# A change to a kernel

A Trainium2 kernel in raw Bass. Each change is traced through the code before it is run; then its result is given, and at the end why.

## The inputs

From the reference program:

~~~python
kernel_name = 'mk_lm_tower_d2_tok_ids768_r4_8aaa90'
~~~

The reference program's inputs, by name, type and shape:

~~~text
x: int32 [8, 512]
L0_tok_wte: float32 [50257, 192]
L0_tok_W_proj: float32 [512, 192]
L0_tok_ln_w: float32 [192]
L0_tok_ln_b: float32 [192]
L0_tok_W_val: float32 [512, 192]
L0_tok_W_out: float32 [192, 512]
L0_tok_trace0: float32 [8, 64, 64]
L0_attn_W_qkv: float32 [192, 576]
L0_attn_W_proj: float32 [192, 192]
L0_attn_b_proj: float32 [192]
L0_attn_proj_mat: float32 [44, 16]
L0_ffn_phi: float32 [192, 64, 1]
L0_ffn_scale: float32 [1]
L0_ffn_w1: float32 [64, 192, 768]
L0_ffn_b1: float32 [64, 768]
L0_ffn_w2: float32 [64, 768, 192]
L0_ffn_b2: float32 [64, 192]
L1_attn_w_qkv: float32 [192, 576]
L1_attn_b_qkv: float32 [576]
L1_attn_w_proj: float32 [192, 192]
L1_attn_b_proj: float32 [192]
L1_ffn_ln1_g: float32 [192]
L1_ffn_ln1_b: float32 [192]
L1_ffn_qkv_w: float32 [192, 576]
L1_ffn_qkv_b: float32 [576]
L1_ffn_proj_w: float32 [192, 192]
L1_ffn_proj_b: float32 [192]
L1_ffn_ln2_g: float32 [192]
L1_ffn_ln2_b: float32 [192]
L1_ffn_gate_w: float32 [192, 8]
L1_ffn_w1: float32 [8, 192, 768]
L1_ffn_b1: float32 [8, 768]
L1_ffn_w2: float32 [8, 768, 192]
L1_ffn_b2: float32 [8, 192]
~~~

## The kernel

This version passes the check below. Parts that the changes do not touch are left out, as marked.

~~~python
import concourse.bass as bass
from concourse import mybir
F32 = mybir.dt.float32
BF16 = mybir.dt.bfloat16
I32 = mybir.dt.int32
U32 = mybir.dt.uint32
ALU = mybir.AluOpType
ACT = mybir.ActivationFunctionType
AX = mybir.AxisListType
RED = bass.bass_isa.ReduceOp
P = 128
B, S, D = 8, 512, 192
T = S // P
NT = B * T
DC = 96
NC = D // DC
TH, TD = 8, 64
NH, HD = 12, 16
NG, HG = 3, 4
NF = 44
NE, HID = 64, 768
NX = 8
KH = HID // P
# ... lines 24 to 30 stand in the diff
E_AT = R_AT + 8 * SLOT
END = 207872
class Cut:
    def __init__(self, arena, at, end):
        self.arena, self.at, self.end = arena, at, end
    def __call__(self, parts, shape, dt=F32):
        n = 1
        for s in shape:
# ... lines 39 to 41 left out
        assert self.at + size <= self.end, (self.at, size, self.end)
        ap = self.arena[0:parts, self.at // 4:(self.at + size) // 4]
        self.at += size
# ... lines 45 to 54 left out
class Link:
    def __init__(self, eng, sem, base=0):
        self.eng, self.sem, self.base, self.n = eng, sem, base, 0
    def __call__(self, ins):
        self.n += 1
        ins.then_inc(self.sem, 1)
        self.eng.wait_ge(self.sem, self.base + self.n)
class Semaphores:
    def __init__(self):
        self.held = []
    def new(self, nc, name):
        self.held.append(nc.alloc_semaphore(name))
# ... lines 67 to 70 left out
        runs = []
# ... lines 72 to 78 left out
            def _(pool):
                for a, b in runs:
                    pool.sem_clear(range(a, b))
# ... lines 82 to 85 left out
class Signal:
    def __init__(self, nc, name, per=1, credit=0):
        self.sem, self.per, self.credit = SEMS.new(nc, name), per, credit
    def start(self, eng):
        if self.credit:
            eng.sem_inc(self.sem, self.credit)
    def wait(self, eng, b, k):
        eng.wait_ge(self.sem, b * self.per + (k + self.credit))
# ... lines 94 to 103 left out
def setup(nc, m, io):
    m.arena_t = nc.alloc_sbuf_tensor("arena", [P, END // 4], F32)
    m.arena = m.arena_t.ap()
    m.ps = nc.alloc_psum_tensor("ps", [P, 8, 512], F32).ap()
    c = Cut(m.arena, C_AT, R_AT)
    m.H = Cut(m.arena, H_AT, X_AT)(P, [B, T, D])
    m.X = Cut(m.arena, X_AT, C_AT)(P, [B, T, D])
    m.ident = c(P, [P])
# ... lines 112 to 118 left out
    m.one = c(P, [1])
    m.sc = c(P, [32])
    m.small = c
    slot = lambda off, parts, n: m.arena[0:parts, R_AT // 4:E_AT // 4].rearrange(
# ... lines 123 to 129 stand in the diff
    e = Cut(m.arena, E_AT, END)
    QT = e(DC, [NC, B, T, P + 1])
    QN = [e(P, [T, D]) for _ in range(2)]
    TS = [e(P, [2, D]) for _ in range(2)]
    QTs = [e(DC, [NC, T, P + 1]) for _ in range(2)]
    w = Cut(m.arena, R_AT + 4 * SLOT, E_AT)
# ... lines 136 to 143 left out
    ps = m.ps
    sem = lambda name: SEMS.new(nc, name)
    s_idx, s_w, s_const, s_rows, s_tok = sem("idx_loaded"), sem("tok_weights_loaded"), sem("constants_set"), \
        [nc.alloc_semaphore(f"rows_gathered{b}") for b in range(B)], sem("tok_ready")
# ... lines 148 to 157 left out
    with nc.Block(no_gpsimd_drain=True) as block:
        @block.sync
        def _(sp):
            sp.dma_start(idx, io.x.rearrange("b (p t) -> p b t", t=T)).then_inc(s_idx, 16)
            for dst, src in ((lnw, io.tok_ln_w.partition_broadcast(P)), (lnb, io.tok_ln_b.partition_broadcast(P)),
                             (WpT, io.tok_WpT.rearrange("(c p) n -> p c n", c=NC)),
                             (WvT, io.tok_WvT.rearrange("(c p) n -> p c n", c=NC)),
                             (WoT, io.tok_WoT.rearrange("(h p) n -> p h n", h=TH)),
                             (Wp, io.tok_W_proj.rearrange("(h p) n -> p h n", h=TH)),
                             (tr0, io.tok_trace0T.rearrange("h q p -> q h p"))):
                sp.dma_start(dst, src).then_inc(s_w, 16)
        @block.gpsimd
        def _(pool):
            pool.memset(m.ident, 0.0).then_inc(s_const, 1)
# ... lines 172 to 176 left out
            pool.affine_select(out=m.ident, in_=m.ident, compare_op=ALU.not_equal, fill=1.0, base=0,
                               pattern=[[-1, P]], channel_multiplier=1).then_inc(s_const, 1)
            pool.affine_select(out=shift, in_=shift, compare_op=ALU.not_equal, fill=1.0, base=-1,
                               pattern=[[-1, P]], channel_multiplier=1).then_inc(s_const, 1)
            pool.wait_ge(s_const, 7)
            pool.tensor_copy(m.identb, m.ident).then_inc(s_const, 1)
            pool.wait_ge(s_idx, 16)
            for b in range(B):
# ... lines 185 to 188 left out
                if b:
                    pool.wait_ge(s_rows[b - 1], 16 * T)
                    pool.sem_inc(s_tok, 1)
            pool.wait_ge(s_rows[B - 1], 16 * T)
            pool.sem_inc(s_tok, 1)
        @block.vector
        def _(v):
            v.memset(QT[:, :, :, :, 0], 0.0)
            v.wait_ge(s_w, 16 * 7)
            def stats(half):
# ... lines 199 to 207 left out
                v.sem_inc(s_v, 1)
                v.wait_ge(s_std, half + 1)
                link(v.reciprocal(part(m.rstd), part(m.wk[2])))
            def rows(b, j):
# ... lines 212 to 218 left out
                v.tensor_tensor(QN[j], QN[j], lnb[:, None, :].to_broadcast([P, T, D]), ALU.add).then_inc(s_qn, 1)
# ... lines 220 to 240 left out
            v.sem_inc(s_hc, 2)
# ... lines 242 to 251 left out
        def _(act):
            act.wait_ge(s_const, 5)
            act.sem_inc(s_qtc, 1)
# ... lines 255 to 263 left out
            for half in range(2):
                some = lambda a: a.rearrange("p b t -> p (b t)")[:, NH2 * half:NH2 * (half + 1)]
                act.wait_ge(s_v, half + 1)
                act.activation(some(m.wk[2]), some(m.var), ACT.Sqrt, bias=m.eps, scale=1.0 / D).then_inc(s_std, 1)
# ... lines 268 to 277 left out
        def _(pe):
            pe.wait_ge(s_const, 7)
            pe.wait_ge(s_w, 16 * 7)
            pe.sem_inc(s_tsfree, 2)
# ... lines 282 to 333 left out
            pe.sem_inc(s_h, 2)
# ... lines 335 to 345 left out
def layer_norm_constants(nc, m, name):
# ... lines 347 to 350 left out
    def vector(v):
        ln_constants(v, Link(v, s_chain), st, work, dm, mean, var)
        v.sem_inc(s_var, 1)
        v.wait_ge(s_std, 1)
        Link(v, s_chain, 6)(v.reciprocal(rstd, work))
    def scalar(act):
        act.wait_ge(s_var, 1)
        act.wait_ge(s_chain, 6)
        act.activation(work, var, ACT.Sqrt, bias=m.eps, scale=1.0 / D).then_inc(s_std, 1)
    return vector, scalar
def linear_attention(nc, m, io):
# ... lines 362 to 375 left out
    XN = g1(P, [T, D])
    zrow, mask, little = g1(P, [D]), g1(2 * NF, [2, HD]), g1(P, [1])
    gmax, nstab = m.sc[:, 0:1], m.sc[:, 1:2]
    ps, xts = m.ps, io.la_xt
    sem = lambda name: SEMS.new(nc, name)
    S1 = lambda n, per=1, credit=1: Signal(nc, f"la_{n}", per, credit)
    ln_v, ln_s = layer_norm_constants(nc, m, "la_ln")
    s_w, s_bd, s_wx, s_wxc, s_mask = (sem(f"la_{n}") for n in (
        "weights_loaded", "zeros_set", "wx_ready", "wx_copied", "mask_set"))
    with nc.Block(no_gpsimd_drain=True) as block:
        @block.sync
        def _(sp):
# ... lines 388 to 391 left out
            sp.dma_start(W, io.la_W.rearrange("(c p) n -> p c n", c=NC)).then_inc(s_w, 16)
            sp.dma_start(Wp[:, 0, :], io.la_Wproj[0:P, :]).then_inc(s_w, 16)
            sp.dma_start(Wp[0:D - P, 1, :], io.la_Wproj[P:D, :]).then_inc(s_w, 16)
# ... lines 395 to 401 stand in the diff
            pool.memset(zrow, 0.0).then_inc(s_bd, 1)
            pool.memset(little, 1e-4)
            pool.memset(mask, 1.0).then_inc(s_mask, 1)
            pool.wait_ge(s_mask, 1)
            pool.affine_select(out=mask, in_=mask, compare_op=ALU.is_ge, fill=0.0, base=0,
                               pattern=[[-NF, 2], [0, HD]], channel_multiplier=1).then_inc(s_mask, 1)
            pool.wait_ge(s_mask, 2)
            pool.affine_select(out=mask, in_=mask, compare_op=ALU.is_ge, fill=0.0, base=NF - 1,
                               pattern=[[NF, 2], [0, HD]], channel_multiplier=-1).then_inc(s_mask, 1)
        @block.scalar
        def _(act):
            ln_s(act)
        @block.tensor
        def _(pe):
            pe.wait_ge(s_w, 16 * 11)
            for s in range(2):
                for c in range(NC):
                    for half in range(2):
                        ins = pe.matmul(ps[0:DC, 4 * s + 2 * c + half, 0:FH],
                                        WT[:, 2 * s + half, c * DC:(c + 1) * DC], BD, start=True, stop=True)
            ins.then_inc(s_wx, 1)
# ... lines 423 to 435 left out
        for at, w, bank, to in ((0, D + FH, 0, 0), (D + FH, FH, 1, D)):
# ... lines 437 to 447 left out
    xn, xt, xc, kp, kd = S1("rows_normed"), S1("rows_turned"), S1("rows_turned_copied"), \
# ... lines 449 to 451 left out
    with nc.Block(no_gpsimd_drain=True) as block:
        @block.vector
        def _(v):
            xn.start(v)
            kd.start(v)
            def norm(b):
                xt.wait(v, b, 0)
# ... lines 459 to 484 left out
        def _(pool):
            pool.wait_ge(s_mx, 1)
            pool.partition_all_reduce(gmax, gmax, P, RED.max).then_inc(s_gm, 1)
        @block.scalar
        def _(act):
            xc.start(act)
            for j in range(2):
                act.sem_inc(s_xs[j], 1)
            with act.Fori(0, B // 2) as i:
                for j in range(2):
                    b = 2 * i + j
                    xt.wait(act, b, 1)
                    prev(act, kp, i, j)
                    act.wait_ge(s_xs[j], 16 * i + 1)
                    act.activation(XTs[j], ps[0:DC, 4:6, :], ACT.Copy).then_inc(xc.sem, 1)
        @block.sync
        def _(sp):
            with sp.Fori(0, B // 2) as i:
                for j in range(2):
                    b = 2 * i + j
                    xc.wait(sp, b, 1)
                    sp.dma_start(xts[bass.ds(b, 1)].rearrange("o p c s -> (o p) c s"), XTs[j]).then_inc(s_xs[j], 16)
            for j in range(2):
                sp.wait_ge(s_xs[j], 16 * (B // 2) + 1)
        @block.tensor
        def _(pe):
            xt.start(pe)
            kp.start(pe)
            def turn(b):
                xn.wait(pe, b, 1)
                xc.wait(pe, b, 0)
# ... lines 516 to 518 left out
                ins.then_inc(xt.sem, 1)
            def batch(b, j, ahead):
                xc.wait(pe, b, 1)
# ... lines 522 to 538 left out
    with nc.Block(no_gpsimd_drain=True) as block:
        @block.sync
        def _(sp):
            with sp.Fori(0, B // 2) as i:
                for j in range(2):
                    b = 2 * i + j
                    prev(sp, vp, i, j)
                    sp.dma_start(XTs[j], xts[bass.ds(b, 1)].rearrange("o p c s -> (o p) c s")).then_inc(xl[j], 16)
        @block.scalar
        def _(act):
            for s in (ke, kvs):
                s.start(act)
            def exp(b):
                keys = KD[:, bass.ds(b, 1), :, :].rearrange("p o t f -> p (o t f)")
                act.activation(keys, keys, ACT.Exp, bias=nstab).then_inc(ke.sem, 1)
# ... lines 554 to 648 left out
    with nc.Block(no_gpsimd_drain=True) as block:
        @block.sync
        def _(sp):
            with sp.Fori(0, B // 2) as i:
                for j in range(2):
                    b = 2 * i + j
                    prev(sp, qp, i, j)
                    sp.dma_start(XTs[j], xts[bass.ds(b, 1)].rearrange("o p c s -> (o p) c s")).then_inc(xq[j], 16)
                    prev(sp, num, i, j)
                    sp.dma_start(KX[j].rearrange("p w a k d -> p (w a k d)"),
                                 KVA[:, bass.ds(b, 1)].rearrange("p o w a k d -> p (o w a k d)")).then_inc(xq[j], 16)
        @block.vector
        def _(v):
# ... lines 662 to 677 left out
            def normalise(b, half):
                rows = slice(0, P if half == 0 else D - P)
# ... lines 680 to 683 left out
            def add(b):
                rows = m.H[:, bass.ds(b, 1), :, :].rearrange("p o (a t) d -> p (o a) t d", t=2)
# ... lines 686 to 783 left out
GE = 4
def ring_load(eng, m, io, g, half, sem, parts=(1, 2)):
    row = (lambda w, j: w[GE * g + j]) if isinstance(g, int) else (
        lambda w, j: w[bass.ds(GE * g + j, 1)].rearrange("o a b -> (o a) b"))
# ... lines 788 to 794 left out
    if 1 in parts:
        e = slice(GE * half, GE * half + GE)
        rows = slice(GE * g, GE * g + GE) if isinstance(g, int) else bass.ds(GE * g, GE)
        eng.dma_start(m.W1[DC:DC + 1, e, 0, :], io.sm_b1[rows, :][None, :, :]).then_inc(sem, 16)
RING = 16 * (2 * GE + 1)
def soft_moe(nc, m, io):
# ... lines 801 to 803 left out
    two = lambda parts, shape: [g2(parts, shape) for _ in range(2)]
    XB, XT, LT, DT = two(P, [T, D]), two(DC, [NC, S]), two(NE, [S]), two(NE, [S])
    LN_, CN, DN = two(P, [T, NE]), two(P, [T, NE]), two(P, [T, NE])
    XS = g2(DC + 1, [NC, NE, B])
# ... lines 808 to 810 left out
    HG, HT = [g2(P, [HID]) for _ in range(2)], [g2(P, [KH, P]) for _ in range(2)]
    YS = [g2(P, [D]) for _ in range(2)]
    YB = g2(NE, [B, D])
    b2 = g2(NE, [D])
# ... lines 815 to 817 left out
    ps = m.ps
    sem = lambda name: SEMS.new(nc, name)
    ln_v, ln_s = layer_norm_constants(nc, m, "sm_ln")
    s_w, s_sq, s_sum, s_nr, s_ch, s_n = (sem(f"sm_{n}") for n in (
        "weights_loaded", "phi_squared", "phi_summed", "phi_norm", "prep_chain", "row_norms"))
    with nc.Block(no_gpsimd_drain=True) as block:
        @block.sync
        def _(sp):
            sp.dma_start(phi, io.sm_phi.rearrange("(c p) n o -> p c (n o)", c=NC)).then_inc(s_w, 16)
            sp.dma_start(scale, io.sm_scale.partition_broadcast(DC)).then_inc(s_w, 16)
            sp.dma_start(b2, io.sm_b2).then_inc(s_w, 16)
            ring_load(sp, m, io, 0, 0, m.ring[0])
            ring_load(sp, m, io, 1, 1, m.ring[1])
# ... lines 831 to 853 left out
        def _(act):
            ln_s(act)
            act.activation(nrm, m.var, ACT.Sqrt).then_inc(s_n, 1)
            act.wait_ge(s_sum, 1)
            act.activation(phisq[:, 0, :], ps[0:DC, 0, 0:NE], ACT.Sqrt).then_inc(s_nr, 1)
        @block.tensor
        def _(pe):
            pe.wait_ge(s_sq, 1)
            pe.wait_ge(s_ch, 1)
            for c in range(NC):
                ins = pe.matmul(ps[0:DC, 0, 0:NE], ones, phisq[:, c, :], start=(c == 0), stop=(c == NC - 1))
            ins.then_inc(s_sum, 1)
    S1 = lambda n: Signal(nc, f"sm_{n}", 1, 2)
    xb, xt, xc, lg, lc, ln, dt, dn, dnc, cx, cc, ct, ctc, xs, xsc = (S1(n) for n in (
# ... lines 868 to 991 left out
    st, hp, gl, tp, tc, yp, yc = (Signal(nc, f"sm_{n}", 1, 2) for n in (
# ... lines 993 to 1060 left out
        def _(sp):
            with sp.Fori(0, NGR // 2 - 1) as i:
                for j in range(2):
                    for part, read in ((1, hp), (2, yp)):
                        read.wait(sp, 2 * i + j, 1)
                        ring_load(sp, m, io, 2 * i + (2 + j), j, m.ring[j], (part,))
# ... lines 1067 to 1098 left out
        def _(act):
            cst.start(act)
            with act.Fori(0, B // 2) as i:
                for j in range(2):
                    b = 2 * i + j
                    yo.wait(act, b, -1)
                    act.activation(CS[j], CT[:, b, :], ACT.Copy).then_inc(cst.sem, 1)
# ... lines 1106 to 1118 left out
def quantised_attention(nc, m, io):
# ... lines 1120 to 1122 left out
    half = lambda a: a.rearrange("p b g s -> p b (g s)").bitcast(BF16)[:, :, NG * S:2 * NG * S].rearrange(
        "p b (g s) -> p b g s", g=NG)
# ... lines 1125 to 1129 left out
    after = g2.at
# ... lines 1131 to 1139 left out
    ps = m.ps
    sem = lambda name: SEMS.new(nc, name)
    ln_v, ln_s = layer_norm_constants(nc, m, "qa_ln")
    s_w, s_z, s_ch, s_am, s_ar, s_mg, s_tw, s_x = (sem(f"qa_{n}") for n in (
        "weights_loaded", "padding_zeroed", "prep_chain", "maxima", "maxima_of_all", "magic_set", "w_scaled",
        "rows_normed"))
# ... lines 1146 to 1148 left out
    with nc.Block(no_gpsimd_drain=True) as block:
        @block.sync
        def _(sp):
# ... lines 1152 to 1155 left out
            for j in range(HG):
                rows = slice(32 * j, 32 * j + HD)
# ... lines 1158 to 1163 left out
        def _(pool):
            pool.memset(WPf, 0.0).then_inc(s_z, 1)
            pool.memset(BQ, 0.0).then_inc(s_z, 1)
            pool.memset(magic, MAGIC)
            pool.memset(WQ, 0.0)
            pool.memset(am, 0.0).then_inc(s_z, 1)
            pool.wait_ge(s_am, 1)
            pool.partition_all_reduce(am, am, P, RED.max).then_inc(s_ar, 1)
# ... lines 1172 to 1199 left out
        def _(act):
            ln_s(act)
    S1 = lambda n, per=1, credit=1: Signal(nc, f"qa_{n}", per, credit)
    tm, xq, xt, xc, qk, ev, vp, vd = S1("x_scaled"), S1("x_rounded"), S1("x_turned"), S1("x_turned_copied"), \
# ... lines 1204 to 1206 left out
    with nc.Block(no_gpsimd_drain=True) as block:
        @block.scalar
        def _(act):
            for s in (tm, xc, ev):
                s.start(act)
            def scale(b):
                xq.wait(act, b, 0)
                act.activation(TMP[:, 0:T * D], batch_of(m.X, b).rearrange("p o t d -> p (o t d)"), ACT.Identity,
                               bias=magic, scale=inv[:, 0:1]).then_inc(tm.sem, 1)
# ... lines 1216 to 1282 left out
        def _(pool):
            pool.wait_ge(s_mx, 1)
            pool.partition_all_reduce(am2, am2, P, RED.max).then_inc(s_mr, 1)
        @block.tensor
        def _(pe):
            for s in (xt, qk, vp):
                s.start(pe)
            def turn(b):
# ... lines 1291 to 1293 left out
                for c in range(NC):
                    for t in range(T):
                        at = c * S + t * P
# ... lines 1297 to 1331 left out
    with nc.Block(no_gpsimd_drain=True) as block:
# ... lines 1333 to 1360 left out
        def _(pool):
            for j in range(2):
                pool.memset(QM[j].rearrange("p h s -> p (h s)").bitcast(F32), 0.0).then_inc(s_qz, 1)
        @block.sync
        def _(sp):
            sp.wait_ge(s_on, 1)
            rq.wait(sp, B - 1, 3)
            for j in range(HG):
                rows = slice(32 * j + HD, 32 * j + HD + 3)
                sp.dma_start(KI[rows].rearrange("p b g s -> p b (g s)"),
                             ones[0:3, None, :].to_broadcast([3, B, NG * S])).then_inc(s_one, 16)
# ... lines 1372 to 1379 left out
    with nc.Block(no_gpsimd_drain=True) as block:
# ... lines 1381 to 1407 left out
        def _(v):
            nbs.start(v)
            with v.Fori(0, B) as b:
                def bias(n):
# ... lines 1412 to 1441 left out
    with nc.Block(no_gpsimd_drain=True) as block:
# ... lines 1443 to 1467 left out
        def _(pool):
            pool.wait_ge(s_b, 1)
            pool.partition_all_reduce(pmax, pmax, P, RED.max).then_inc(s_c, 1)
        @block.scalar
        def _(act):
            act.wait_ge(s_a, 2)
            act.activation(W_, RS, ACT.Ln, scale=s_p).then_inc(s_ln, 1)
        @block.tensor
        def _(pe):
# ... lines 1477 to 1479 left out
            for b in range(B):
                for t in range(T):
                    at = b % 2 * S + t * P
# ... lines 1483 to 1486 left out
        def _(sp):
            sp.wait_ge(s_bc, 1)
            for k in range(3):
                for h in range(NH):
                    row = 32 * (h % HG) + HD + k
                    sp.dma_start(QI[row:row + 1, :, h // HG, :], BT[k * NH + h:k * NH + h + 1, :, :]
                                 ).then_inc(s_q, 16)
# ... lines 1494 to 1502 left out
    av, of = Signal(nc, "qa_read_out", NU, NU + 1), Signal(nc, "qa_out_stored", NG, 2)
# ... lines 1504 to 1556 left out
        def _(act):
            pe_.start(act)
            with act.Fori(0, B) as b:
                for n in range(NU):
                    st.wait(act, b, n + 1)
                    rd.wait(act, b, n - 1)
                    act.activation(PF[n % 2], ps[:, 2 * (n % 3):2 * (n % 3) + 2, :].rearrange("p a s -> p (a s)"),
                                   ACT.Exp, scale=c_exp).then_inc(pe_.sem, 1)
# ... lines 1565 to 1568 left out
            def out(b, j, g):
                OFb = OF[:, bass.ds(b, 1), g, :].rearrange("p o s -> p (o s)")
                av.wait(v, b, 2 * HG * (g + 1))
                v.tensor_scalar(OFb, ps[:, 6 + (j + g) % 2, :], s_o, None, ALU.mult).then_inc(of.sem, 1)
                of.wait(v, b, g + 1)
                v.tensor_reduce(OM[:, bass.ds(b, 1), g], OFb, AX.X, ALU.max, apply_absolute_value=True
                                ).then_inc(s_om, 1)
# ... lines 1576 to 1592 left out
        def _(pool):
            pool.wait_ge(s_f, 1)
            pool.partition_all_reduce(am3, am3, P, RED.max).then_inc(s_g, 1)
# ... lines 1596 to 1629 left out
        def _(act):
            to.start(act)
            act.wait_ge(s_e, 3)
            with act.Fori(0, B) as b:
                oq.wait(act, b, 0)
                act.activation(TMP, OF[:, b, :, :].rearrange("p g s -> p (g s)"), ACT.Identity, bias=magic,
                               scale=inv3).then_inc(to.sem, 1)
# ... lines 1637 to 1654 left out
def routed_attention(nc, m, io):
# ... lines 1656 to 1662 left out
    XN, XT = g2(P, [T, D]), g2(DC + 1, [NC, S])
# ... lines 1664 to 1666 left out
    ps, ra = m.ps, m.wk[1]
    parts, shifts = io.ra_parts, io.ra_shifts
    sem = lambda name: SEMS.new(nc, name)
    ln_v, ln_s = layer_norm_constants(nc, m, "ra_ln")
    s_w, s_z, s_ch, s_v4, s_s4 = (sem(f"ra_{n}") for n in (
        "weights_loaded", "padding_set", "prep_chain", "var_ready", "std_ready"))
# ... lines 1673 to 1686 left out
        def _(pool):
            pool.memset(Wp, 0.0).then_inc(s_z, 1)
            pool.memset(V.rearrange("p b (n k d) -> p (b n) k d", k=2, d=HD)[:, :, 1, :], 1.0).then_inc(s_z, 1)
            pool.wait_ge(s_z, 2)
            for j in range(2):
                pool.memset(ST_[j][1][KR:KR + 3, :, :], 1.0).then_inc(s_z, 1)
# ... lines 1693 to 1707 left out
        def _(act):
            ln_s(act)
            act.wait_ge(s_v4, 1)
            act.activation(m.wk[2], m.wk[2], ACT.Sqrt, bias=m.eps).then_inc(s_s4, 1)
    S1 = lambda n, per=1, credit=1: Signal(nc, f"ra_{n}", per, credit)
    NU = 2 * NH
    xn, xt, xc, qp, qc, vd = S1("rows_normed"), S1("rows_turned"), S1("rows_turned_copied"), \
        S1("qkv_products", 5), S1("q_k_copied", 4), S1("v_stored")
    rest, p1, p2 = S1("part0_off", 2), S1("part1_rounded", 2), S1("part2_stored", 2)
# ... lines 1717 to 1725 left out
    with nc.Block(no_gpsimd_drain=True) as block:
# ... lines 1727 to 1809 left out
        def _(pe):
# ... lines 1811 to 1820 left out
            def product(b, s, c):
# ... lines 1822 to 1824 left out
                rows = DC + 1 - c
# ... lines 1826 to 1829 left out
            def values(b, t):
                if t == 0:
                    qc.wait(pe, b, 2)
                for c in range(NC):
                    rows = DC + 1 - c
# ... lines 1835 to 1869 left out
        def _(pool):
            pool.memset(BPP, 0.0).then_inc(s_bz, 1)
        @block.vector
        def _(v):
            l = Link(v, s_c)
            l(v.tensor_scalar(M, M, -1.0, None, ALU.mult))
            v.wait_ge(s_bz, 1)
            for k in range(3):
                l(v.tensor_copy(BP[:, :, k, :], M))
                if k < 2:
                    l(v.tensor_tensor(M, M, BP[:, :, k, :], ALU.subtract))
        @block.tensor
        def _(pe):
            pe.wait_ge(s_c, 6)
            for b in range(B):
                for t in range(T):
                    ins = pe.transpose(ps[:, b, 0:S // 2].bitcast(BF16)[:, t * P:(t + 1) * P],
                                       BPP[:, b * T + t, :], m.identb)
            ins.then_inc(s_bt, 1)
        @block.scalar
        def _(act):
            act.wait_ge(s_bt, 1)
            for b in range(B):
                ins = act.activation(BT[:, b, :], ps[0:3 * NH, b, 0:S // 2].bitcast(BF16), ACT.Copy)
            ins.then_inc(s_bc, 1)
        @block.sync
        def _(sp):
            sp.wait_ge(s_bc, 1)
            sp.dma_start(shifts.rearrange("b n s -> n b s"), BT).then_inc(s_sh, 16)
            sp.wait_ge(s_sh, 16)
# ... lines 1900 to 1910 left out
    with nc.Block(no_gpsimd_drain=True) as block:
# ... lines 1912 to 1993 left out
        def _(v):
# ... lines 1995 to 1997 left out
            def add_projection(b, j):
                rows = m.X[:, bass.ds(b, 1), :, :].rearrange("p o t d -> p (o t) d")
                for half in range(2):
                    pr.wait(v, b, half + 1)
                    v.tensor_tensor(rows[:, 2 * half:2 * half + 2, :],
                                    ps[:, 6 + j, 0:2 * D].rearrange("p (t d) -> p t d", t=2),
                                    rows[:, 2 * half:2 * half + 2, :], ALU.add).then_inc(xx.sem, 1)
# ... lines 2005 to 2007 left out
            def batch(b, j, behind):
                link = Link(v, s_l3, b * PER)
                rows = m.X[:, bass.ds(b, 1), :, :].rearrange("p o t d -> p (o t) d")
# ... lines 2011 to 2014 left out
                link(v.tensor_tensor(rows, rows, bp[:, None, :].to_broadcast([P, T, D]), ALU.add))
# ... lines 2016 to 2027 left out
            batch(0, 0, False)
            with v.Fori(0, B // 2 - 1) as i:
                batch(2 * i + 1, 1, True)
# ... lines 2031 to 2040 stand in the diff
    mark = e.at
    XT, XS = [e(DC, [NC, S]) for _ in range(2)], [e(P, [T, D]) for _ in range(2)]
    gb = e(DC, [2, NC])
    ps, NR = m.ps, B * T
    xd, yd = io.routed_in, io.routed_out
    sem = lambda name: SEMS.new(nc, name)
    ln_v, ln_s = layer_norm_constants(nc, m, "re_ln")
    s_w = sem("re_small_loaded")
    with nc.Block(no_gpsimd_drain=True) as block:
        @block.sync
        def _(sp):
# ... lines 2052 to 2072 stand in the diff
    S1 = lambda n, per=1, credit=1: Signal(nc, f"re_{n}", per, credit)
    xa, xt, xc, lp, lc = (S1(n, 1, 2) for n in (
        "rows_normed", "rows_turned", "rows_turned_copied", "gate_logits", "gate_logits_copied"))
    s_lk = sem("re_norm_chain")
    with nc.Block(no_gpsimd_drain=True) as block:
        @block.vector
        def _(v):
            xa.start(v)
            lc.start(v)
            def norm(b, j):
                xt.wait(v, b, -1)
# ... lines 2084 to 2088 left out
                rows = XA[:, bass.ds(b, 1), :, :].rearrange("p o t d -> p (o t) d")
                xa.wait(v, b, 1)
                v.tensor_tensor(rows, XS[j], lg_[:, None, :].to_broadcast([P, T, D]), ALU.mult).then_inc(s_lk, 1)
# ... lines 2092 to 2106 left out
        def _(act):
            xc.start(act)
            with act.Fori(0, B // 2) as i:
                for j in range(2):
                    b = 2 * i + j
                    xt.wait(act, b, 1)
                    lp.wait(act, b, -1)
                    for c in range(NC):
                        ins = act.activation(XT[j][:, c, :], ps[0:DC, 4 * j + c, :], ACT.Identity,
                                             bias=gb[:, 1, c:c + 1], scale=gb[:, 0, c:c + 1])
                    ins.then_inc(xc.sem, 1)
        @block.tensor
        def _(pe):
            xt.start(pe)
            lp.start(pe)
            def turn(b, j):
                xa.wait(pe, b, 1)
                xc.wait(pe, b, -1)
# ... lines 2125 to 2128 left out
                ins.then_inc(xt.sem, 1)
            def logits(b, j):
                xc.wait(pe, b, 1)
# ... lines 2132 to 2145 left out
    r = Cut(m.arena, mark, END)
    OH = [r(P, [NR, NX]) for _ in range(2)]
    MB, before, allb = r(P, [NR, NX], BF16), r(P, [P], BF16), r(P, [P], BF16)
    TA, TB_, TOT = r(P, [NR, NX]), r(P, [NR, NX]), r(P, [NR, NX])
    io8, ioT, d, IF = r(P, [NX]), r(P, [NTILE]), r(P, [NR]), r(P, [NR, 2])
    CI, PD, EA, EB = r(P, [NX], I32), r(P, [NX]), r(P, [NX]), r(P, [NX])
    CMP = r(P, [NTILE, NX])
# ... lines 2153 to 2164 stand in the diff
            pool.wait_ge(s_ir, 4)
            pool.affine_select(out=before, in_=before, compare_op=ALU.is_gt, fill=0.0, base=0,
                               pattern=[[1, P]], channel_multiplier=-1).then_inc(s_ir, 1)
            pool.wait_ge(m.zero_filled, 16)
            pool.wait_ge(s_pl, 1)
            for b in range(B):
                for t in range(T):
                    for k in range(2):
                        n = b * T + t
                        pool.indirect_dma_start(xd, bass.IndirectOffsetOnAxis(ap=POS[:, n, k:k + 1], axis=0),
                                                XA[:, b, t, :], None).then_inc(s_sc[k], 16)
            for k in range(2):
                pool.wait_ge(s_sc[k], 16 * NR)
        @block.scalar
        def _(act):
            act.wait_ge(s_d, 1)
            act.activation(d, d, ACT.Exp).then_inc(s_e, 1)
        @block.tensor
        def _(pe):
            pe.wait_ge(s_ir, 5)
            pe.wait_ge(s_m, 1)
            flat = MB.rearrange("p n x -> p (n x)")
            pe.matmul(ps[:, 0, 0:NR * NX], before, flat, start=True, stop=True)
            pe.matmul(ps[:, 1, 0:NR * NX], allb, flat, start=True, stop=True).then_inc(s_k, 1)
        @block.vector
        def _(v):
# ... lines 2191 to 2200 left out
            for k in range(2):
                ins = v.tensor_tensor(OH[k], io8[:, None, :].to_broadcast([P, NR, NX]),
                                      IF[:, :, k:k + 1].to_broadcast([P, NR, NX]), ALU.is_equal)
# ... lines 2204 to 2209 left out
            v.wait_ge(s_k, 1)
            l(v.tensor_copy(TOT, ps[:, 1, 0:NR * NX].rearrange("p (n x) -> p n x", n=NR)))
            a, o, step = TOT, TA, 1
            while step < NR:
# ... lines 2214 to 2222 stand in the diff
                v.tensor_copy(y[:, 0:step], x[:, 0:step])
                l(v.tensor_tensor(y[:, step:NX], x[:, step:NX], x[:, 0:NX - step], ALU.add))
                x, y, step = y, (EB if y is EA else EA), 2 * step
            l(v.tensor_tensor(CMP, ioT[:, :, None].to_broadcast([P, NTILE, NX]),
# ... lines 2227 to 2232 stand in the diff
            l(v.tensor_tensor(a, a, y[:, None, :].to_broadcast([P, NR, NX]), ALU.add))
            for k in range(2):
                l(v.tensor_tensor(OH[k], OH[k], a, ALU.mult))
# ... lines 2236 to 2368 stand in the diff
    s_o = nc.alloc_semaphore("out_stored")
    with nc.Block(no_gpsimd_drain=True) as block:
        @block.gpsimd
        def _(pool):
            for b in range(B):
                for t in range(T):
                    for k in range(2):
                        pool.indirect_dma_start(Y[:, b, t, k, :], None, yd, bass.IndirectOffsetOnAxis(
                            ap=POS[:, b * T + t, k:k + 1], axis=0)).then_inc(s_g[b], 16)
                if b:
                    pool.wait_ge(s_g[b - 1], 32 * T)
                    pool.sem_inc(s_y, 1)
            pool.wait_ge(s_g[B - 1], 32 * T)
            pool.sem_inc(s_y, 1)
# ... lines 2383 to 2398 left out
        def _(sp):
            with sp.Fori(0, B) as b:
                sp.wait_ge(s_f, b + 1)
                sp.dma_start(io.out[bass.ds(b, 1)].rearrange("o (p t) d -> (o p) (t d)", t=T),
                             m.H[:, b, :, :].rearrange("p t d -> p (t d)")).then_inc(s_o, 16)
            sp.wait_ge(s_o, 16 * B)
def kernel_program(nc, io):
    io.sm_scratch = nc.dram_tensor("sm_scratch", [NE, B, D], F32).ap()
# ... lines 2407 to 2414 stand in the diff
    stages = [embed_and_trace, linear_attention, soft_moe, quantised_attention,
              routed_attention, routed_experts]
# ... lines 2417 to 2422 stand in the diff
    t = {"x": a["x"], "tok_wte": a["L0_tok_wte"], "tok_W_proj": a["L0_tok_W_proj"],
         "tok_ln_w": a["L0_tok_ln_w"], "tok_ln_b": a["L0_tok_ln_b"],
         "tok_WpT": c(a["L0_tok_W_proj"].T), "tok_WvT": c(a["L0_tok_W_val"].T),
# ... lines 2426 to 2430 left out
         "sm_w2": a["L0_ffn_w2"],
         "qa_W": a["L1_attn_w_qkv"], "qa_b": a["L1_attn_b_qkv"], "qa_Wproj": a["L1_attn_w_proj"],
         "qa_bproj": a["L1_attn_b_proj"],
# ... lines 2434 to 2440 stand in the diff
    import concourse.bacc as bacc
    from concourse.bass_utils import run_bass_kernel_spmd
    nc = bacc.Bacc("TRN2", target_bir_lowering=False, num_devices=1)
    io, arrays = Mem(), {}
    for name, a in layouts(**{k: np.asarray(v) for k, v in inputs.items()}).items():
        arrays[f"in_{name}_dram"] = a = np.ascontiguousarray(a)
        io.__dict__[name] = nc.dram_tensor(f"in_{name}_dram", a.shape, mybir.dt.from_np(a.dtype),
                                           kind="ExternalInput").ap()
    io.out = nc.dram_tensor("out_0_dram", (B, S, D), F32, kind="ExternalOutput").ap()
# ... lines 2450 to 2452 left out
~~~

## The check

Each version is built for the chip and then run in the instruction-level simulator with its race detector on. The run must end, and the outputs must be finite and agree with the reference within bounds. A version can fail by a data race, a semaphore race, a deadlock, NaN or inf, wrong values, a read of memory that it has not written, or a refusal by the build. The simulator fills memory that was never written with NaN and refuses most reads of bytes that still belong to an earlier tile. The race detector takes semaphore waits and drains, with what follows from them, as order. Queue order serves between TensorE's matmuls and transposes, except in the row-tile case below; on another engine it does not order a compute instruction's write after an earlier compute instruction's read, whatever the distance. It also counts as data races, when nothing orders them, two engines on one PSUM bank and 32-partition quadrant, reads included; two matmuls from different row tiles of one tiling mode into one bank and quadrant; and two Pool instructions in which different Q7 cores both read or both write the same 16 partitions, the cores being counted from each operand's start partition. A wait on an engine's compute instruction covers its earlier compute instructions. Most reads of SBUF or PSUM bytes last written under another tensor's name are refused, padding included.

## Change 1, to the kernel above

~~~diff
--- before.py
+++ after.py
@@ -24,7 +24,13 @@
 MAGIC = 12582912.0
 EPS = 1e-5
 IDENT = 8
-NTILE = 2 * NT + NX
+TR = 2 * P
+NTILE = NT + NX - 1
+HH = HID // 2
+W2_AT = HID + HH
+B1_AT = W2_AT + KH * D
+B2_AT = B1_AT + KH + 2
+ROUTED = B2_AT + D
 SLOT = 4 * (2 * HID + KH * D)
 H_AT, X_AT, C_AT = 0, 24576, 49152
 R_AT = C_AT + 6144
@@ -123,7 +129,7 @@
         "p (s w) -> p s w", s=8)[:, :, off:off + n]
     m.W1 = slot(0, 97, 2 * HID).rearrange("p s (c h) -> p s c h", c=2)
     m.ring = [nc.alloc_semaphore(f"ring_half{j}_loaded") for j in range(2)]
-    m.routed_loaded, m.zero_filled = nc.alloc_semaphore("routed_weights_loaded"), nc.alloc_semaphore("zero_filled")
+    m.zero_filled = nc.alloc_semaphore("zero_filled")
     m.W2 = slot(2 * HID, P, KH * D).rearrange("p s (k d) -> p s k d", k=KH)
 def embed_and_trace(nc, m, io):
     tok = m.X
@@ -395,7 +401,7 @@
             sp.dma_start(Wp[D - P:D - P + 1, 1, :], io.la_b[None, :]).then_inc(s_w, 16)
             sp.wait_ge(s_bd, 2)
             sp.dma_start(io.routed_in.rearrange("(p n) d -> p n d", p=P),
-                         zrow[:, None, :].to_broadcast([P, NTILE, D])).then_inc(m.zero_filled, 16)
+                         zrow[:, None, :].to_broadcast([P, NTILE * TR // P, D])).then_inc(m.zero_filled, 16)
         @block.gpsimd
         def _(pool):
             pool.memset(BD, 0.0).then_inc(s_bd, 1)
@@ -2031,10 +2037,11 @@
                 batch(2 * i + 2, 0, True)
             batch(B - 1, 1, True)
             add_projection(B - 1, 1)
+NW = 4
 def routed_experts(nc, m, io):
     e = Cut(m.arena, E_AT, END)
     XA = e(P, [B, T, D])
-    gw, lg_, lb_, b2 = e(DC, [NC, NX]), e(P, [D]), e(P, [D]), e(P, [NX, D])
+    gw, lg_, lb_ = e(DC, [NC, NX]), e(P, [D]), e(P, [D])
     LG, VM = e(P, [B * T, NX]), e(P, [B * T, NX])
     IX = e(P, [B * T, NX], U32)
     GT, POS, TE = e(P, [B * T, 2]), e(P, [B * T, 2], I32), e(P, [NTILE], I32)
@@ -2052,21 +2059,13 @@
             sp.dma_start(gw, io.re_gate.rearrange("(c p) n -> p c n", c=NC)).then_inc(s_w, 16)
             sp.dma_start(lg_, io.re_ln_g.partition_broadcast(P)).then_inc(s_w, 16)
             sp.dma_start(lb_, io.re_ln_b.partition_broadcast(P)).then_inc(s_w, 16)
-            sp.dma_start(b2, io.re_b2.rearrange("e d -> (e d)").partition_broadcast(P)
-                         ).then_inc(s_w, 16)
             with nc.allow_non_contiguous_dma(reason="a few hundred words"):
                 sp.dma_start(gb[:, 0, :], io.re_ln_g.rearrange("(c p) -> p c", c=NC)).then_inc(s_w, 16)
                 sp.dma_start(gb[:, 1, :], io.re_ln_b.rearrange("(c p) -> p c", c=NC)).then_inc(s_w, 16)
-            for x in range(NX):
-                sp.dma_start(m.W1[0:DC, x, :, :], io.re_w1[x].rearrange("(c p) h -> p c h", c=NC)
-                             ).then_inc(m.routed_loaded, 16)
-                sp.dma_start(m.W2[:, x, :, :].rearrange("p k d -> p (k d)"),
-                             io.re_w2[x].rearrange("(p k) d -> p (k d)", k=KH)).then_inc(m.routed_loaded, 16)
-            sp.dma_start(m.W1[DC:DC + 1, :, 0, :], io.re_b1[None, :, :]).then_inc(m.routed_loaded, 16)
         @block.vector
         def _(v):
             ln_v(v)
-            v.wait_ge(s_w, 96)
+            v.wait_ge(s_w, 80)
         @block.scalar
         def _(act):
             ln_s(act)
@@ -2153,12 +2152,24 @@
     s_r, s_ir, s_d, s_e, s_m, s_k, s_pl = (sem(f"re_{n}") for n in (
         "route_chain", "iotas_set", "gate_gap", "gate_exp", "mask_ready", "ranks", "places"))
     s_sc = [nc.alloc_semaphore(f"re_rows_sent{n}") for n in range(2)]
+    s_te = sem("re_tile_experts_known")
+    wcut = Cut(m.arena, R_AT, E_AT)
+    WR = [wcut(P, [ROUTED]) for _ in range(NW)]
+    wl = [nc.alloc_semaphore(f"re_weights_loaded{r}") for r in range(NW)]
+    def load_weights(sp, n):
+        x = sp.value_load(TE[0:1, n:n + 1], min_val=0, max_val=NX - 1)
+        sp.dma_start(WR[n % NW], io.re_w[bass.ds(x, 1)].rearrange("o p w -> (o p) w")).then_inc(wl[n % NW], 16)
     with nc.Block(no_gpsimd_drain=True) as block:
+        @block.sync
+        def _(sp):
+            sp.wait_ge(s_te, 1)
+            for n in range(NW):
+                load_weights(sp, n)
         @block.gpsimd
         def _(pool):
             pool.iota(io8, [[1, NX]], base=0, channel_multiplier=0, allow_small_or_imprecise_dtypes=True
                       ).then_inc(s_ir, 1)
-            pool.iota(ioT, [[P, NTILE]], base=0, channel_multiplier=0, allow_small_or_imprecise_dtypes=True
+            pool.iota(ioT, [[TR, NTILE]], base=0, channel_multiplier=0, allow_small_or_imprecise_dtypes=True
                       ).then_inc(s_ir, 1)
             pool.memset(allb, 1.0).then_inc(s_ir, 1)
             pool.memset(before, 1.0).then_inc(s_ir, 1)
@@ -2214,9 +2225,9 @@
                 v.tensor_copy(o[:, 0:step, :], a[:, 0:step, :])
                 l(v.tensor_tensor(o[:, step:NR, :], a[:, step:NR, :], a[:, 0:NR - step, :], ALU.add))
                 a, o, step = o, (TB_ if o is TA else TA), 2 * step
-            l(v.tensor_scalar(CI, a[:, NR - 1, :], P - 1.0, None, ALU.add))
-            l(v.tensor_scalar(CI, CI, 7, None, ALU.logical_shift_right))
-            l(v.tensor_scalar(CI, CI, 7, None, ALU.logical_shift_left))
+            l(v.tensor_scalar(CI, a[:, NR - 1, :], TR - 1.0, None, ALU.add))
+            l(v.tensor_scalar(CI, CI, 8, None, ALU.logical_shift_right))
+            l(v.tensor_scalar(CI, CI, 8, None, ALU.logical_shift_left))
             l(v.tensor_copy(PD, CI))
             x, y, step = PD, EA, 1
             while step < NX:
@@ -2227,6 +2238,7 @@
                               x[:, None, :].to_broadcast([P, NTILE, NX]), ALU.is_ge))
             l(v.tensor_reduce(ioT, CMP, AX.X, ALU.add))
             l(v.tensor_scalar(TE, ioT, NX - 1.0, None, ALU.min))
+            v.sem_inc(s_te, 1)
             l(v.tensor_tensor(a, a, TOT, ALU.subtract))
             l(v.tensor_tensor(a, ps[:, 0, 0:NR * NX].rearrange("p (n x) -> p n x", n=NR), a, ALU.add))
             l(v.tensor_tensor(y, x, PD, ALU.subtract))
@@ -2236,133 +2248,116 @@
                 l(v.tensor_reduce(IF[:, :, k], OH[k], AX.X, ALU.add))
             v.tensor_copy(POS, IF).then_inc(s_pl, 1)
     w = Cut(m.arena, mark, END)
-    XM, XMT = [w(P, [D]) for _ in range(2)], [w(DC + 1, [NC, P]) for _ in range(2)]
-    HGb, HT, YM = [w(P, [HID]) for _ in range(2)], [w(P, [KH, P]) for _ in range(2)], [w(P, [D]) for _ in range(2)]
+    two = lambda shape: [w(P, shape) for _ in range(2)]
+    XM, XT, HT, YM = two([2, 2 * P]), two([2, TR]), two([KH, TR]), two([2, D])
     xm = [sem(f"re_rows_loaded{j}") for j in range(2)]
     m.ym = [nc.alloc_semaphore(f"re_rows_stored{j}") for j in range(2)]
-    xt, xc, hp, gl, ht, hc, yp, yc = (Signal(nc, f"re_t_{n}", 1, 2) for n in (
-        "rows_turned", "rows_turned_copied", "hidden", "gelu", "hidden_turned", "hidden_turned_copied", "out",
-        "out_copied"))
-    yf = Signal(nc, "re_t_out_buffer_free", 1, 2)
-    xd_t = xd.rearrange("(n p) d -> n p d", p=P)
-    yd_t = yd.rearrange("(n p) d -> n p d", p=P)
+    S2 = lambda n, per=1: Signal(nc, f"re_t_{n}", per, 2 * per)
+    xt, xc, hp, gl, yp, yc, yf = S2("rows_turned"), S2("rows_turned_copied"), S2("hidden", 3), S2("gelu", 3), \
+        S2("out"), S2("out_copied"), S2("out_buffer_free")
+    xd_t = xd.rearrange("(n p h) d -> n p h d", p=P, h=2)
+    yd_t = yd.rearrange("(n p h) d -> n p h d", p=P, h=2)
+    unit = lambda j, k: ps[:, 1 + 3 * j + k // 2, k % 2 * TR:(k % 2 + 1) * TR]
     with nc.Block(no_gpsimd_drain=True) as block:
         @block.sync
         def _(sp):
-            with sp.Fori(0, NTILE // 2) as i:
-                for j in range(2):
-                    n = 2 * i + j
-                    xt.wait(sp, n, -1)
-                    sp.dma_start(XM[j], xd_t[bass.ds(n, 1)].rearrange("o p d -> (o p) d")).then_inc(xm[j], 16)
+            def load_rows(n):
+                xt.wait(sp, n, -1)
+                sp.dma_start(XM[n % 2][:, :, 0:D], xd_t[n]).then_inc(xm[n % 2], 16)
+                sp.dma_start(XM[n % 2][:, :, D:2 * P], xd_t[n][:, :, P:D]).then_inc(xm[n % 2], 16)
+            load_rows(0)
+            load_rows(1)
+            for n in range(NTILE):
+                if n + 2 < NTILE:
+                    load_rows(n + 2)
+                if n + NW < NTILE:
+                    yc.wait(sp, n, 1)
+                    load_weights(sp, n + NW)
         @block.gpsimd
         def _(pool):
             yf.start(pool)
-            with pool.Fori(0, NTILE // 2) as i:
-                for j in range(2):
-                    n = 2 * i + j
-                    yc.wait(pool, n, 1)
-                    pool.dma_start(yd_t[bass.ds(n, 1)].rearrange("o p d -> (o p) d"), YM[j]).then_inc(m.ym[j], 16)
-                    pool.wait_ge(m.ym[j], 16 * (i + 1))
-                    pool.sem_inc(yf.sem, 1)
+            for n in range(NTILE):
+                j = n % 2
+                yc.wait(pool, n, 1)
+                pool.dma_start(yd_t[n], YM[j]).then_inc(m.ym[j], 16)
+                pool.wait_ge(m.ym[j], 16 * (n // 2 + 1))
+                pool.sem_inc(yf.sem, 1)
         @block.tensor
         def _(pe):
-            for s in (xt, hp, ht, yp):
+            for s in (xt, hp, yp):
                 s.start(pe)
-            pe.wait_ge(m.routed_loaded, 16 * (2 * NX + 1))
-            def turn_rows(n, i, j):
-                pe.wait_ge(xm[j], 16 * (i + 1))
+            def turn_rows(n):
+                pe.wait_ge(xm[n % 2], 32 * (n // 2 + 1))
                 xc.wait(pe, n, 0)
-                for c in range(NC):
-                    ins = pe.transpose(ps[0:DC, 0, c * P:(c + 1) * P], XM[j][:, c * DC:(c + 1) * DC], m.ident)
+                for c in range(2):
+                    for h in range(2):
+                        at = c * TR + h * P
+                        ins = pe.transpose(ps[:, 0, at:at + P], XM[n % 2][:, h, c * P:(c + 1) * P], m.ident)
                 ins.then_inc(xt.sem, 1)
-            def hidden(n, j):
-                x = pe.value_load(TE[0:1, bass.ds(n, 1)], min_val=0, max_val=NX - 1)
+            def hidden(n):
+                j, wr = n % 2, WR[n % NW]
+                pe.wait_ge(wl[n % NW], 16 * (n // NW + 1))
                 xc.wait(pe, n, 1)
-                gl.wait(pe, n, -1)
-                for half in range(2):
-                    for c in range(NC):
-                        k = DC + 1 - c
-                        ins = pe.matmul(ps[:, 1 + 2 * j + half, 0:HID // 2], XMT[j][0:k, c, :],
-                                        m.W1[0:k, bass.ds(x, 1), c, half * HID // 2:(half + 1) * HID // 2
-                                             ].rearrange("p o h -> p (o h)"),
-                                        start=(c == 0), stop=(c == NC - 1))
-                ins.then_inc(hp.sem, 1)
-            def turn_hidden(n, j):
-                hc.wait(pe, n, 0)
-                gl.wait(pe, n, 1)
-                for k in range(KH):
-                    ins = pe.transpose(ps[:, 5 + k // 3, k % 3 * P:(k % 3 + 1) * P],
-                                       HGb[j].rearrange("p (q k) -> p k q", k=KH)[:, k, :], m.ident)
-                ins.then_inc(ht.sem, 1)
-            def out(n, j):
-                x = pe.value_load(TE[0:1, bass.ds(n, 1)], min_val=0, max_val=NX - 1)
-                hc.wait(pe, n, 1)
+                gl.wait(pe, n, -3)
+                for i in range(3):
+                    for k in (i, i + 3):
+                        pe.matmul(unit(j, k), wr[:, k * P:(k + 1) * P], XT[j][:, 0, :], start=True, stop=False)
+                    for k in (i, i + 3):
+                        rows = slice(64 * (k // 3), 64 * (k // 3) + 64)
+                        ins = pe.matmul(unit(j, k), wr[rows, HID + i * P:HID + (i + 1) * P], XT[j][rows, 1, :],
+                                        start=False, stop=True)
+                    ins.then_inc(hp.sem, 1)
+            def out(n):
+                j, wr = n % 2, WR[n % NW]
+                gl.wait(pe, n, 3)
                 yc.wait(pe, n, 0)
-                for k in range(KH):
-                    ins = pe.matmul(ps[:, 7, 0:D], HT[j][:, k, :],
-                                    m.W2[:, bass.ds(x, 1), k, :].rearrange("p o d -> p (o d)"),
-                                    start=(k == 0), stop=(k == KH - 1))
+                for h in range(2):
+                    for k in range(KH):
+                        at = W2_AT + k * D
+                        ins = pe.matmul(ps[:, 7, h * D:(h + 1) * D], HT[j][:, k, h * P:(h + 1) * P], wr[:, at:at + D],
+                                        start=(k == 0), stop=(k == KH - 1))
                 ins.then_inc(yp.sem, 1)
-            last = NTILE // 2 - 1
-            turn_rows(0, 0, 0)
-            turn_rows(1, 0, 1)
-            hidden(0, 0)
-            with pe.Fori(0, last) as i:
-                for j in range(2):
-                    n = 2 * i + j
-                    turn_hidden(n, j)
-                    turn_rows(n + 2, i + 1, j)
-                    hidden(n + 1, 1 - j)
-                    out(n, j)
-            turn_hidden(NTILE - 2, 0)
-            hidden(NTILE - 1, 1)
-            out(NTILE - 2, 0)
-            turn_hidden(NTILE - 1, 1)
-            out(NTILE - 1, 1)
+            turn_rows(0)
+            turn_rows(1)
+            hidden(0)
+            for n in range(NTILE):
+                if n + 2 < NTILE:
+                    turn_rows(n + 2)
+                if n + 1 < NTILE:
+                    hidden(n + 1)
+                out(n)
         @block.scalar
         def _(act):
             gl.start(act)
-            with act.Fori(0, NTILE // 2) as i:
-                for j in range(2):
-                    n = 2 * i + j
-                    hp.wait(act, n, 1)
-                    ht.wait(act, n, -1)
-                    act.activation(HGb[j].rearrange("p (a h) -> p a h", a=2),
-                                   ps[:, 1 + 2 * j:3 + 2 * j, 0:HID // 2], ACT.Gelu).then_inc(gl.sem, 1)
+            for n in range(NTILE):
+                j = n % 2
+                yp.wait(act, n, -1)
+                for i in range(3):
+                    hp.wait(act, n, i + 1)
+                    for k in (i, i + 3):
+                        at = B1_AT + k
+                        ins = act.activation(HT[j][:, k, :], unit(j, k), ACT.Gelu, bias=WR[n % NW][:, at:at + 1])
+                    ins.then_inc(gl.sem, 1)
         @block.vector
         def _(v):
-            for s in (xc, hc, yc):
-                s.start(v)
-            for j in range(2):
-                v.memset(XMT[j][DC:DC + 1, 0, :], 1.0)
-            def rows(n, j):
+            xc.start(v)
+            yc.start(v)
+            def rows(n):
                 xt.wait(v, n, 1)
-                hp.wait(v, n, -1)
-                v.tensor_copy(XMT[j][0:DC], ps[0:DC, 0, 0:NC * P].rearrange("p (c q) -> p c q", c=NC)
-                              ).then_inc(xc.sem, 1)
-            def hidden(n, j):
-                ht.wait(v, n, 1)
-                yp.wait(v, n, -1)
-                v.tensor_copy(HT[j].rearrange("p (a k) q -> p a (k q)", a=2), ps[:, 5:7, 0:3 * P]
-                              ).then_inc(hc.sem, 1)
-            def out(n, j):
-                x = v.value_load(TE[0:1, bass.ds(n, 1)], min_val=0, max_val=NX - 1)
+                hp.wait(v, n, -3)
+                v.tensor_copy(XT[n % 2].rearrange("p c q -> p (c q)"), ps[:, 0, :]).then_inc(xc.sem, 1)
+            def out(n):
                 yp.wait(v, n, 1)
                 yf.wait(v, n, -1)
-                v.tensor_tensor(YM[j], ps[:, 7, 0:D], b2[:, bass.ds(x, 1), :].rearrange("p o d -> p (o d)"),
-                                ALU.add).then_inc(yc.sem, 1)
-            last = NTILE // 2 - 1
-            rows(0, 0)
-            rows(1, 1)
-            with v.Fori(0, last) as i:
-                for j in range(2):
-                    n = 2 * i + j
-                    hidden(n, j)
-                    rows(n + 2, j)
-                    out(n, j)
-            for j in range(2):
-                hidden(NTILE - 2 + j, j)
-                out(NTILE - 2 + j, j)
+                b2 = WR[n % NW][:, B2_AT:B2_AT + D]
+                v.tensor_tensor(YM[n % 2], ps[:, 7, 0:2 * D].rearrange("p (h d) -> p h d", h=2),
+                                b2[:, None, :].to_broadcast([P, 2, D]), ALU.add).then_inc(yc.sem, 1)
+            rows(0)
+            rows(1)
+            for n in range(NTILE):
+                if n + 2 < NTILE:
+                    rows(n + 2)
+                out(n)
     Y = Cut(m.arena, R_AT, E_AT)(P, [B, T, 2, D])
     s_g = [nc.alloc_semaphore(f"re_rows_back{b}") for b in range(B)]
     s_y, s_a, s_f = sem("re_rows_ready"), sem("re_sum_chain"), sem("re_sum_ready")
@@ -2407,8 +2402,8 @@
     io.la_xt = nc.dram_tensor("la_xt", [B, DC, NC, S], F32).ap()
     io.ra_parts = nc.dram_tensor("ra_parts", [B, 2, 3, NC, DC, S], BF16).ap()
     io.ra_shifts = nc.dram_tensor("ra_shifts", [B, 3 * NH, S], BF16).ap()
-    io.routed_in = nc.dram_tensor("routed_in", [NTILE * P, D], F32).ap()
-    io.routed_out = nc.dram_tensor("routed_out", [NTILE * P, D], F32).ap()
+    io.routed_in = nc.dram_tensor("routed_in", [NTILE * TR, D], F32).ap()
+    io.routed_out = nc.dram_tensor("routed_out", [NTILE * TR, D], F32).ap()
     SEMS.held.clear()
     m = Mem()
     setup(nc, m, io)
@@ -2417,6 +2412,13 @@
     for stage in stages:
         stage(nc, m, io)
         SEMS.recycle(nc, [m.ident_set])
+def routed_rows(w1, b1, w2, b2):
+    import numpy as np
+    by_unit = lambda a: a.reshape(NX, KH, P, -1).transpose(0, 2, 1, 3).reshape(NX, P, -1)
+    rest = np.concatenate([w1[:, P:D, 0:HH], w1[:, P:D, HH:HID]], axis=1)
+    every = np.broadcast_to(b2[:, None, :], (NX, P, D))
+    return np.concatenate([w1[:, 0:P, :], rest, by_unit(w2), by_unit(b1), np.zeros((NX, P, 2), np.float32), every],
+                          axis=2)
 def layouts(**a):
     import numpy as np
     c = np.ascontiguousarray
@@ -2434,7 +2436,7 @@
          "ra_W": a["L1_ffn_qkv_w"], "ra_b": a["L1_ffn_qkv_b"], "ra_Wproj": a["L1_ffn_proj_w"],
          "ra_bproj": a["L1_ffn_proj_b"], "ra_ln1_g": a["L1_ffn_ln1_g"], "ra_ln1_b": a["L1_ffn_ln1_b"],
          "re_ln_g": a["L1_ffn_ln2_g"], "re_ln_b": a["L1_ffn_ln2_b"], "re_gate": a["L1_ffn_gate_w"],
-         "re_w1": a["L1_ffn_w1"], "re_b1": a["L1_ffn_b1"], "re_w2": a["L1_ffn_w2"], "re_b2": a["L1_ffn_b2"]}
+         "re_w": routed_rows(a["L1_ffn_w1"], a["L1_ffn_b1"], a["L1_ffn_w2"], a["L1_ffn_b2"])}
     return t
 def kernel(**inputs):
     import numpy as np
~~~

### Trace

1. Hunks in order.
- Constants: TR=256, NTILE=32+8-1=39, HH=384, W2_AT=1152, B1_AT=2304, B2_AT=2312, ROUTED=2504.
- setup: `routed_loaded` dropped.
- Zero fill of routed_in: 78 rows per partition.
- NW=4; b2 tile dropped.
- Resident expert loads dropped; s_w wait 96 to 80.
- New s_te, WR[4] in R_AT..E_AT, wl[4], `load_weights` on SP; ioT step TR.
- Rounding of counts to 256.
- `v.sem_inc(s_te, 1)` after TE.
- Expert block rewritten: XM, XT, HT, YM; signals xt, xc, hp(per 3), gl(per 3), yp, yc, yf; PSUM banks 0, 1..6 via `unit`, 7.
- DRAM scratch 39·256 rows; `routed_rows` packs re_w.

2. Sizes and counts. Worst tile count: 8192 rows, padding at most 8·255=2040, total at most 10232, so at most 39 whole tiles; NTILE suffices. Zero fill 128·78=9984=39·256 rows. SLOT=4·(1536+1152)=10752, region 86016 bytes; WR takes 4·10016=40064. E_AT=55296+86016=141312, leaving 66560; XA 24576 plus small tiles before `mark` about 5 KiB; w takes 2·(2048+2048+6144+1536)=23552, well inside. s_w: gw, lg_, lb_, two gb loads = 5·16=80, as waited. `routed_rows` widths 768+384+1152+6+2+192=2504; `rest` has 64+64=128 rows.

3. TE to SP. `l(v.tensor_scalar(TE, ...))` makes the vector engine wait on its completion before `v.sem_inc(s_te, 1)`; `sp.wait_ge(s_te, 1)` precedes `value_load`. WR first writes land at least two blocks after any earlier use of that region; the last of those earlier users are in omitted lines. The wl loads are waited by PE at `16*(n//NW+1)`. Reload of slot n%4 follows `yc.wait(sp, n, 1)` = n+3, out(n) on the vector engine, which followed yp(n), which followed `gl.wait(pe, n, 3)`; the PE, ACT bias and b2 readers of tile n are all done, and PE's earlier wl wait precedes it as well.

4. XM. Two DMAs per tile fill columns 0:192 and 192:256, on xm[j], waited at 32·(n//2+1), the full count. `xt.wait(sp, n, -1)` = n+1: for n=2 it needs credit 2 plus turn_rows(0), the last reader of XM[0]. The transposes write four 128-column blocks filling bank 0; `xc.wait(pe, n, 0)` = n+2 means copy n-1 has read it. XT[j][:,1,:] holds features 128..191 twice, on rows 0..63 and 64..127, matching `rest`.

5. The bank map. `unit(j,k)` is bank 1+3j+k//2, columns (k%2)·256 onward. For j=0: k0, k1 in bank 1; k2, k3 in bank 2; k4, k5 in bank 3. Each unit spans all 128 partitions, so all four quadrants.
- i=0: k0 (bank 1, cols 0:256), k3 (bank 2, cols 256:512).
- i=1: k1 (bank 1, cols 256:512), k4 (bank 3, cols 0:256).
- i=2: k2 (bank 2, cols 0:256), k5 (bank 3, cols 256:512).
Within one i the two open groups are in different banks, so no `start=True` clears a partner's bits; the group in the other half of a bank is closed before the next start.

6. Does ACT read a bank while PE writes it? Run n=0. After i=0 PE does `ins.then_inc(hp.sem, 1)`, hp=7. ACT waits `hp.wait(act, 0, 1)` = 0+1+6=7, then reads unit(0,0) in bank 1 and unit(0,3) in bank 2. PE goes straight into i=1: `pe.matmul(unit(j, k), wr[:, k*P:(k+1)*P], ...)` with k=1 writes bank 1, cols 256:512. The only gl wait in `hidden` is `gl.wait(pe, n, -3)` before the loop, 3n+3=3 for n=0, met by the credit of 6. ACT's read of bank 1 waits only for i=0, and PE's i=1 write waits for nothing from ACT. The same repeats: ACT reads k3 in bank 2 unordered with the i=2 write of k2, and ACT's i=1 read of k4 in bank 3 is unordered with the write of k5. The Trainium skill, "PSUM — Partial Sum Buffer", states that two engines on one bank and quadrant collide even at disjoint columns. The check counts exactly this. It is present on tile 0 and on every tile to 38, on every schedule, since no wait orders the pair.

7. Row tiles in the same function. The second matmuls use 64 rows: k<3 rows 0:64, k≥3 rows 64:128. Bank 2 gets k3 from rows 64:128 at i=0 and k2 from rows 0:64 at i=2, with no semaphore wait on PE between them. The same skill page says different row tiles may not write one bank together without software ordering. Full 128-row matmuls lie between the two in program order; whether the detector takes that as order is not printed. A second candidate of the same class, later than the one in step 6.

8. Across tiles. `gl.wait(pe, n, -3)` = 3n+3 means 3(n-1) gelu steps, all of tile n-2, the last reader of banks of parity j. HT[j] rewrite: `yp.wait(act, n, -1)` = n+1, out(n-2) done. XT[j] rewrite: `hp.wait(v, n, -3)` covers hidden(n-2). Bank 7: `yc.wait(pe, n, 0)` covers the vector read of tile n-1; groups h=0 and h=1 run one after the other, the second start clearing bits only. YM[j]: `yf.wait(v, n, -1)` needs the store of n-2, which Pool waits for in full before `sem_inc`. These hold.

9. Progress. PE order: turn 0, 1, hidden 0, then turn n+2, hidden n+1, out n. turn_rows(2) needs xc=4, rows(1), and xm from load_rows(2), needing xt=3. rows(2) needs hp=9, hidden(0), issued earlier. SP at n issues load_rows(n+2), then waits yc(n); out(n) needs only turn n+2, already loaded. hidden(4) in trip 3 needs the reload issued after yc(0). Last trip n=38, j=0, only out(38). No cycle appears.

10. Removed waits and build. The `routed_loaded` wait goes with its semaphore; no printed line still names it. SP now makes 39 unrolled `value_load` calls; the Trainium skill does not say whether registers are reclaimed, so nothing follows from the printed lines. The bias operand is a [128,1] SBUF slice, legal for ScalarE; the vector add has one PSUM input.

11. Weighing. Sizes, layouts, counts and progress close. The unordered ScalarE read of bank 1 against the TensorE write of k=1 in hidden(0) is certain and is met at the first tile; the row-tile pair in bank 2 is possible and comes after it. The forecast is a failure by PSUM bank conflict, reported as a data race.

Verdict before the run: it fails with a data race (chance of passing: 7 in 100).

### Result

The version failed with a data race.

~~~text
PsumBankConflict: PSUM bank conflict (core 0): PE WRITE(ps) and the earlier PE WRITE(ps) both use PSUM bank 2, partitions 0-31, and nothing orders them: the earlier instruction is PE instruction #5232 and engine PE is only synchronized with PE instructions through #5224. PSUM collision: two Tensor Engine matmuls from different row tiles (stationary operands at SBUF partitions 64 and 0, tiling mode 64x128) write the same PSUM bank quadrant (partitions 0-127 and 0-127) without ordering. The PE array runs different row tiles of one tiling mode concurrently; on trn2 this is NRT error 1004 (PSUM_COLLISION) at 4 or more fp32 columns per matmul and silently wrong sums at 1-2 columns.
Prior Instruction I-13216 :  PE Matmult out=[dt.float32@ps_set+1280:[[4096, 128], [1, 256]]] in=[dt.float32@arena_set+3370040:[[51968, 64], [1, 256]], dt.float32@arena_set+3340544:[[51968, 64], [1, 128]]] start_tensor_calc=False stop_tensor_calc=True tile_size=(64, 128) tile_position=(64, 0)  update:S[re_t_hidden]++1
Current Instruction I-13223 :  PE Matmult out=[dt.float32@ps_set+1024:[[4096, 128], [1, 256]]] in=[dt.float32@arena_set+44088:[[51968, 64], [1, 256]], dt.float32@arena_set+14848:[[51968, 64], [1, 128]]] start_tensor_calc=False stop_tensor_calc=True tile_size=(64, 128) tile_position=(0, 0) 
~~~

## Trying a fix

Step 7 found this: I-13216 is k=3's 64-row matmul at row 64 and I-13223 is k=2's at row 0, both in bank 2. PE needs a completion wait between them. Step 6's ScalarE overlap is mended too, since ACT may start only after the tile's third `hp`.

~~~diff
--- before.py
+++ after.py
@@ -2303,4 +2303,6 @@
                     for k in (i, i + 3):
                         pe.matmul(unit(j, k), wr[:, k * P:(k + 1) * P], XT[j][:, 0, :], start=True, stop=False)
+                    if i == 2:
+                        hp.wait(pe, n, 2)
                     for k in (i, i + 3):
                         rows = slice(64 * (k // 3), 64 * (k // 3) + 64)
@@ -2334,5 +2336,5 @@
                 yp.wait(act, n, -1)
                 for i in range(3):
-                    hp.wait(act, n, i + 1)
+                    hp.wait(act, n, 3)
                     for k in (i, i + 3):
                         at = B1_AT + k
~~~

Bank 2 is the only bank with both row tiles; the wait for 3n+8 counts both increments already issued, so PE cannot block on itself. ACT now reads only after all three steps, and PE returns to that parity's banks after `gl.wait(pe, n, -3)`. Across tiles the same chain orders the row tiles. Remaining risks are the unrolled `value_load` calls on SP and any later fault that the first conflict hid. Chance of passing: 84 in 100.

The patched version passed the check.

The patched version passed the simulated check; it was not run on a chip. The patch cures the fault. "Bank 2 is the only bank with both row tiles" is false: for j=1 bank 5 holds k=2 and k=3 too, and the same wait covers it. That wait also covers the matmuls of `i == 1`, which `hp.wait(pe, n, 1)` would leave free. ScalarE no longer overlaps the matmuls of its own tile. Neither hunk was run alone, so the run does not prove that the ScalarE hunk is needed.

## Why change 1 failed

The deciding rule is in the check and the message: queue order does not serve between matmuls from different row tiles of one tiling mode that write one PSUM bank and quadrant. The Trainium skill, "PSUM — Partial Sum Buffer", agrees that software must order such writes. Before the change the matmuls of `hidden` all started at partition 0, so no two row tiles met in a bank.

Whether this pair overlaps on a chip, with six matmuls between, four of them 128-row, was not run. The ScalarE pair would likely collide there by the same page; not run.

The trace in hindsight. The forecast was right, but by a pair that its verdict did not rest on. Step 6's ScalarE read against the k=1 write is unordered in the code, unreported in the failing run, and ordered in the patched version by `hp.wait(act, n, 3)`. Step 7 held the reported pair. Its "whether the detector takes that as order is not printed" is false: the check excepts row tiles from queue order. Its "later than the one in step 6" holds only for the order of the writes in PE's program. Step 11's "possible and comes after it" is false as a forecast: no wait lies between the pair on any schedule, and it was reported first. Step 3 left the earlier users of WR's region to omitted lines. The 39 `value_load` calls of step 10 built.

To carry over. When matmuls from different row tiles of one tiling mode (here rows 0:64 and 64:128) write one PSUM bank, list for each bank and 32-partition quadrant which row tiles write it and look for a semaphore wait or a drain that orders them; program order on TensorE does not satisfy this check, even with other matmuls in between.
